# A change to a kernel

A Trainium2 kernel in raw Bass. Each change is traced through the code before it is run; then its result is given, and at the end why.

## The inputs

The reference program's inputs, by name, type and shape:

~~~text
r_uid: int32 [1024]
r_mid: int32 [1024]
r_cat: int32 [1024]
r_historical_mid: int32 [1024, 200]
r_historical_cat: int32 [1024, 200]
r_mask: int32 [1024, 200]
L0_rec_user_table: float32 [100000, 64]
L0_rec_mat_table: float32 [1000000, 64]
L0_rec_cat_table: float32 [1000, 64]
L0_rec_lau_w1: float32 [512, 256]
L0_rec_lau_b1: float32 [256]
L0_rec_lau_w2: float32 [256, 128]
L0_rec_lau_b2: float32 [128]
L0_rec_lau_w3: float32 [128, 1]
L0_rec_lau_b3: float32 [1]
L0_rec_bn0_g: float32 [448]
L0_rec_bn0_b: float32 [448]
L0_rec_mlp_w1: float32 [448, 512]
L0_rec_mlp_b1: float32 [512]
L0_rec_bn1_g: float32 [512]
L0_rec_bn1_b: float32 [512]
L0_rec_mlp_w2: float32 [512, 256]
L0_rec_mlp_b2: float32 [256]
L0_rec_bn2_g: float32 [256]
L0_rec_bn2_b: float32 [256]
L0_rec_mlp_w3: float32 [256, 2]
L0_rec_mlp_b3: float32 [2]
~~~

## The kernel

This version passes the check below.

~~~python
from contextlib import ExitStack
import concourse.bass as bass
from concourse import mybir
F32 = mybir.dt.float32
I32 = mybir.dt.int32
F16 = mybir.dt.float16
BF16 = mybir.dt.bfloat16
ALU = mybir.AluOpType
ACT = mybir.ActivationFunctionType
AX = mybir.AxisListType
P = 128
B, T, E = 1024, 200, 64
F = 2 * E
GB = 16
U = P // GB
J = T // U
G = B // GB
RING = 4
NP = 2 * T
H1, H2 = 256, 128
C1 = H1 // P
WR = 4
PAIRS = GB // 2
K = 12
QUAD = 4
QUADS = [(j, min(QUAD, K - j)) for j in range(0, K, QUAD)]
CAT_AT = {1 + n: (j // QUAD, j, min(2, K - j)) for n, j in enumerate(range(0, K, 2))}
QUAD_AT = {2 * i: i for i in range(len(QUADS))}
PLAIN = [(j, min(QUAD, J - j)) for j in range(K, J, QUAD)]
TR_AT = {4: [QUADS[0], PLAIN[0]], 5: [QUADS[1], PLAIN[1]], 6: PLAIN[2:], 7: QUADS[2:]}
TR_ORDER = [chunk for q in sorted(TR_AT) for chunk in TR_AT[q]]
NCH = len(TR_ORDER)
BT = B // P
M1, M2, NO = 512, 256, 2
DX = 7 * E
EPS = 1e-5
NCAT = 1000
NC = -(-NCAT // P)
BIG = 2.0 ** 31
HALF = 512
def build(nc, ins, out):
    with ExitStack() as ctx:
        def sb(name, shape, dt=F32):
            return ctx.enter_context(nc.sbuf_tensor(name, shape, dt))
        def sem(name):
            return ctx.enter_context(nc.semaphore(name))
        w = {k[len("L0_rec_"):]: v for k, v in ins.items() if k.startswith("L0_rec_")}
        idx = sb("idx", [P, RING, 2, J], I32)
        hist = [sb(f"hist{s}", [P, J, F]) for s in range(RING)]
        histT = sb("histT", [P, 2, GB, T])
        h1T = sb("h1T", [P, 2, C1, NP])
        h2f = sb("h2f", [P, 2, NP])
        h2T = sb("h2T", [P, 2, 2, GB * T], F16)
        onehot = sb("onehot", [P, 2, NC, QUAD * P], BF16)
        catrow = sb("catrow", [P, QUAD * P], F16)
        catf = sb("catf", [P, K], F16)
        table = sb("table", [P, NC, 3, E], BF16)
        catid = sb("catid", [P, NC])
        cati = sb("cati", [P, NC], I32)
        identh = sb("identh", [P, P], F16)
        weff = sb("weff", [P, WR, 2, H1])
        wsum = sb("wsum", [P, J, 2, GB])
        xT = sb("xT", [P, 4, B])
        cbT = sb("cbT", [P, C1, B])
        cur_s = sb("cur_s", [P, RING, GB])
        cb_s = sb("cb_s", [P, RING, C1, GB])
        valid = sb("valid", [P, G, J])
        off = sb("off", [P, G, J])
        mraw = off[:, :, :].bitcast(I32)
        maskf = sb("maskf", [P, G, J])
        wmean = sb("wmean", [P, G, J])
        w1 = sb("w1", [P, 4, H1])
        wac = sb("wac", [P, H1])
        wbc = sb("wbc", [P, H1])
        w2 = sb("w2", [P, C1, H2])
        w2h = sb("w2h", [P, C1, H2])
        w3 = sb("w3", [P, 1])
        w3p = sb("w3p", [P, 3], BF16)
        w3r = sb("w3r", [P, 1])
        w3h = sb("w3h", [P, P])
        vec = sb("vec", [P, 8])
        b1v, b2v, b3v = vec[:, 0:2], vec[:, 2:3], vec[:, 3:4]
        b2f, b3f = vec[:, 4:5], vec[:, 5:6]
        onesP = sb("onesP", [P, P])
        neg1 = sb("neg1", [1, 1])
        ident = sb("ident", [P, P])
        same = sb("same", [P, P])
        blk = sb("blk", [P, GB])
        cidx = sb("cidx", [P, 3, BT], I32)
        cnt = sb("cnt", [P, G])
        rcnt = sb("rcnt", [P, G])
        s3 = sb("s3", [P, J])
        sc = sb("sc", [P, J])
        gm = sb("gm", [1, GB])
        scm = sb("scm", [P, J])
        ex = sb("ex", [P, J])
        pr = sb("pr", [P, J])
        mx = sb("mx", [P, 1])
        gmx = sb("gmx", [1, P])
        nmx = sb("nmx", [P, 1])
        rs = sb("rs", [P, 1])
        rden = sb("rden", [P, 1])
        w3m = sb("w3m", [P, M2 // P, NO])
        gb0 = sb("gb0", [P, 2, 4])
        gb1 = sb("gb1", [P, 3, M1 // P])
        gb2 = sb("gb2", [P, 3, M2 // P])
        b3m = sb("b3m", [P, NO])
        st = sb("st", [P, 4, 2, 6])
        mv = sb("mv", [P, 4, 2])
        bs = sb("bs", [P, 7, 4])
        outs = sb("outs", [P, BT, NO])
        h2w = h2T[:, :, :, :].rearrange("p s a n -> p (s a n)").bitcast(F32)
        W0 = GB * T
        curg = h2w[:, W0:W0 + BT * F].rearrange("p (k f) -> p k f", k=BT)
        userg = h2w[:, W0 + BT * F:W0 + BT * (F + E)].rearrange("p (k f) -> p k f", k=BT)
        tabf = histT[:, 1, :, :].rearrange("p b n -> p (b n)")[:, 0:NC * E].rearrange("p (c e) -> p c e", c=NC)
        mlpw = onehot[:, :, :, :].rearrange("p a c n -> p (a c n)").bitcast(F32)
        w1m = mlpw[:, 0:4 * M1].rearrange("p (c n) -> p c n", c=4)
        w2m = mlpw[:, 4 * M1:4 * M1 + (M1 // P) * M2].rearrange("p (c n) -> p c n", n=M2)
        y1 = h2w[:, 0:4 * B].rearrange("p (c n) -> p c n", c=4)
        y2 = histT[:, :, :, :].rearrange("p a b n -> p (a b n)")[:, 0:2 * B].rearrange("p (c n) -> p c n", c=2)
        ps = [ctx.enter_context(nc.psum_tensor(f"ps{i}", [P, 512], F32)) for i in range(8)]
        l1_ps = ps[0:2]
        l2_ps = ps[2]
        tr_ps = ps[3:5]
        row_ps = ps[6]
        cat_ps = ps[7]
        s_ps = ps[5][:, 0:3 * J]
        nmx_ps = ps[5][:, 80:81]
        den_ps = ps[5][:, 81:82]
        sum_ps = ps[5][:, 96:128]
        mx_ps = ps[5][0:1, P:2 * P]
        gathered = [sem(f"gathered{s}") for s in range(RING)]
        idx_ready = [sem(f"idx_ready{s}") for s in range(RING)]
        hist_free = sem("hist_free")
        gather_begun = sem("gather_begun")
        load_begun = sem("load_begun")
        weights_ready = sem("weights_ready")
        mlp_ready = sem("mlp_ready")
        mask_ready = sem("mask_ready")
        table_ready = sem("table_ready")
        cidx_ready = sem("cidx_ready")
        cur_ready = sem("cur_ready")
        consts0 = sem("consts0")
        consts = sem("consts")
        setup_dve = sem("setup_dve")
        setup_pe = sem("setup_pe")
        tr_done = sem("tr_done")
        tr_out = sem("tr_out")
        catf_ready = sem("catf_ready")
        row_done = sem("row_done")
        row_out = sem("row_out")
        onehot_ready = sem("onehot_ready")
        cat_done = sem("cat_done")
        cat_out = sem("cat_out")
        cur_out = sem("cur_out")
        weff_ready = sem("weff_ready")
        l1_done = sem("l1_done")
        h1_ready = sem("h1_ready")
        l2_done = sem("l2_done")
        h2_ready = sem("h2_ready")
        h2_split = sem("h2_split")
        l3_done = sem("l3_done")
        parts_added = sem("parts_added")
        biased = sem("biased")
        masked = sem("masked")
        mx_ready = sem("mx_ready")
        mxt_done = sem("mxt_done")
        gm_ready = sem("gm_ready")
        gmx_ready = sem("gmx_ready")
        nmx_done = sem("nmx_done")
        nmx_ready = sem("nmx_ready")
        exp_done = sem("exp_done")
        den_done = sem("den_done")
        rden_ready = sem("rden_ready")
        pr_ready = sem("pr_ready")
        wsum_ready = sem("wsum_ready")
        sums_out = sem("sums_out")
        bn_dve = sem("bn_dve")
        mlp_pe = sem("mlp_pe")
        mlp_act = sem("mlp_act")
        out_ready = sem("out_ready")
        var_ready = sem("var_ready")
        root_ready = sem("root_ready")
        stored = sem("stored")
        setup_dve_chain = sem("dve_chain")
        mid_v = ins["r_historical_mid"].rearrange("b (u j) -> (b u) j", u=U)
        cat_v = ins["r_historical_cat"].rearrange("b (u j) -> (b u) j", u=U)
        mask_v = ins["r_mask"].rearrange("(g b) (u j) -> (b u) g j", g=G, u=U)
        def columns(half, q):
            return half.rearrange("p (j b u) -> p b j u", j=J, u=U)[:, 2 * q:2 * q + 2, :, :]
        NCAT2 = len(CAT_AT)
        NG = 2 * J - K
        NWD = 6
        NMD = 15
        block = ctx.enter_context(nc.Block())
        @block.sync
        def _(sp):
            for k, n in enumerate(("r_mid", "r_cat", "r_uid")):
                sp.dma_start(cidx[:, k, :], ins[n].rearrange("(p k) -> p k", k=BT)).then_inc(cidx_ready, 16)
            for s in range(RING):
                sp.dma_start(idx[:, s, 0, :], mid_v[s * P:(s + 1) * P, :]).then_inc(idx_ready[s], 16)
                sp.dma_start(idx[:, s, 1, :], cat_v[s * P:(s + 1) * P, :]).then_inc(idx_ready[s], 16)
            sp.dma_start(w1[:, :, :], w["lau_w1"].rearrange("(c p) n -> p c n", p=P)).then_inc(weights_ready, 16)
            sp.dma_start(w2[:, :, :], w["lau_w2"].rearrange("(c p) n -> p c n", p=P)).then_inc(weights_ready, 16)
            sp.dma_start(w3[:, :], w["lau_w3"]).then_inc(weights_ready, 16)
            sp.dma_start(b1v, w["lau_b1"].rearrange("(c p) -> p c", p=P), allow_slow_non_contiguous=True).then_inc(weights_ready, 16)
            sp.dma_start(b2v, w["lau_b2"].rearrange("(p a) -> p a", a=1)).then_inc(weights_ready, 16)
            sp.dma_start(b3v, w["lau_b3"].rearrange("(a n) -> a n", a=1).broadcast_to([P, 1])).then_inc(weights_ready, 16)
            full = NCAT // P * P
            sp.dma_start(tabf[:, 0:NC - 1, :], w["cat_table"][0:full, :].rearrange("(c p) e -> p c e", p=P)).then_inc(table_ready, 16)
            sp.dma_start(tabf[0:NCAT - full, NC - 1, :], w["cat_table"][full:NCAT, :]).then_inc(table_ready, 16)
            sp.dma_start(mraw, mask_v).then_inc(mask_ready, 16)
            sp.dma_start(w3m[:, :, :], w["mlp_w3"].rearrange("(c p) n -> p c n", p=P)).then_inc(mlp_ready, 16)
            for k, n in enumerate(("bn0_g", "bn0_b")):
                sp.dma_start(gb0[0:E, k, 0:1], w[n][0:E].rearrange("(p a) -> p a", a=1)).then_inc(mlp_ready, 16)
                sp.dma_start(gb0[:, k, 1:4], w[n][E:DX].rearrange("(c p) -> p c", p=P), allow_slow_non_contiguous=True).then_inc(mlp_ready, 16)
            for k, n in enumerate(("bn1_g", "bn1_b", "mlp_b1")):
                sp.dma_start(gb1[:, k, :], w[n].rearrange("(c p) -> p c", p=P), allow_slow_non_contiguous=True).then_inc(mlp_ready, 16)
            for k, n in enumerate(("bn2_g", "bn2_b", "mlp_b2")):
                sp.dma_start(gb2[:, k, :], w[n].rearrange("(c p) -> p c", p=P), allow_slow_non_contiguous=True).then_inc(mlp_ready, 16)
            sp.dma_start(b3m[:, :], w["mlp_b3"].rearrange("(a n) -> a n", a=1).broadcast_to([P, NO])).then_inc(mlp_ready, 16)
            with sp.Fori(1, G // RING) as it:
                for s in range(RING):
                    sp.wait_ge(gathered[s], it * (NG * 16))
                    sp.sem_inc(load_begun, 1)
                    sp.wait_ge(catf_ready, it * RING + (s - RING + 1))
                    row = it * (RING * P) + s * P
                    sp.dma_start(idx[:, s, 0, :], mid_v[bass.ds(row, P), :]).then_inc(idx_ready[s], 16)
                    sp.dma_start(idx[:, s, 1, :], cat_v[bass.ds(row, P), :]).then_inc(idx_ready[s], 16)
            sp.wait_ge(cat_done, G * NCAT2)
            sp.dma_start(w1m[0:E, 0, :], w["mlp_w1"][0:E, :]).then_inc(mlp_ready, 16)
            sp.dma_start(w1m[:, 1:4, :], w["mlp_w1"][E:DX, :].rearrange("(c p) n -> p c n", p=P)).then_inc(mlp_ready, 16)
            sp.dma_start(w2m[:, :, :], w["mlp_w2"].rearrange("(c p) n -> p c n", p=P)).then_inc(mlp_ready, 16)
            sp.wait_ge(out_ready, 1)
            sp.dma_start(out.rearrange("(p k) n -> p k n", k=BT), outs[:, :, :]).then_inc(stored, 16)
            sp.wait_ge(stored, 16)
        @block.gpsimd
        def _(pool):
            def gather(dst, table, col, done):
                nc.gpsimd.indirect_dma_start(out=dst, out_offset=None, in_=table,
                                             in_offset=bass.IndirectOffsetOnAxis(ap=col, axis=0)).then_inc(done, 16)
            nc.gpsimd.memset(onesP[:, :], 1.0).then_inc(consts0, 1)
            nc.gpsimd.memset(neg1[:, :], -1.0).then_inc(consts0, 1)
            nc.gpsimd.iota(cati[:, :], pattern=[[P, NC]], base=0, channel_multiplier=1).then_inc(consts, 1)
            pool.wait_ge(cidx_ready, 48)
            for k in range(BT):
                gather(curg[:, k, 0:E], w["mat_table"], cidx[:, 0, k:k + 1], cur_ready)
                gather(curg[:, k, E:F], w["cat_table"], cidx[:, 1, k:k + 1], cur_ready)
                gather(userg[:, k, :], w["user_table"], cidx[:, 2, k:k + 1], cur_ready)
            pool.wait_ge(consts0, 2)
            nc.gpsimd.affine_select(out=ident[:, :], in_=onesP[:, :], compare_op=ALU.is_equal, fill=0.0, base=0,
                                    pattern=[[-1, P]], channel_multiplier=1).then_inc(consts0, 1)
            sv = same[:, :].rearrange("p (b u) -> p b u", u=U)
            ov = onesP[:, :].rearrange("p (b u) -> p b u", u=U)
            nc.gpsimd.affine_select(out=sv, in_=ov, compare_op=ALU.is_ge, fill=0.0, base=0,
                                    pattern=[[-U, GB], [0, U]], channel_multiplier=1).then_inc(consts0, 1)
            nc.gpsimd.affine_select(out=blk[:, :], in_=onesP[:, 0:GB], compare_op=ALU.is_ge, fill=0.0, base=0,
                                    pattern=[[-U, GB]], channel_multiplier=1).then_inc(consts0, 1)
            pool.wait_ge(consts0, 5)
            nc.gpsimd.affine_select(out=sv, in_=sv, compare_op=ALU.is_ge, fill=0.0, base=U - 1,
                                    pattern=[[U, GB], [0, U]], channel_multiplier=-1).then_inc(consts, 1)
            nc.gpsimd.affine_select(out=blk[:, :], in_=blk[:, :], compare_op=ALU.is_ge, fill=0.0, base=U - 1,
                                    pattern=[[U, GB]], channel_multiplier=-1).then_inc(consts, 1)
            with pool.Fori(0, G // RING) as it:
                for s in range(RING):
                    pool.wait_ge(idx_ready[s], it * 32 + 32)
                    pool.wait_ge(hist_free, it * RING + (s + 1))
                    pool.sem_inc(gather_begun, 1)
                    for j in range(J):
                        gather(hist[s][:, j, 0:E], w["mat_table"], idx[:, s, 0, j:j + 1], gathered[s])
                        if j >= K:
                            gather(hist[s][:, j, E:F], w["cat_table"], idx[:, s, 1, j:j + 1], gathered[s])
        @block.tensor
        def _(pe):
            mm = nc.tensor.matmul
            pe.sem_inc(hist_free, RING)
            pe.wait_ge(cur_ready, 3 * BT * 16)
            pe.wait_ge(consts0, 5)
            for k in range(BT):
                nc.tensor.transpose(ps[k // 4][:, (k % 4) * P:(k % 4 + 1) * P], curg[:, k, :], ident[:, :])
                t = nc.tensor.transpose(ps[2 + k // 4][0:E, (k % 4) * P:(k % 4 + 1) * P], userg[:, k, :], ident[:, :])
            t.then_inc(setup_pe, 1)
            pe.wait_ge(setup_dve, 1)
            for c in range(C1):
                mm(ps[4][:, 0:1], w2h[:, c, :], onesP[:, 0:1], start=(c == 0), stop=(c == C1 - 1))
            mm(ps[5][:, 0:1], w3h[:, :], onesP[:, 0:1], start=True, stop=True)
            pe.wait_ge(consts, 3)
            mm(ps[5][:, 64:64 + G], same[:, :], cnt[:, :], start=True, stop=True).then_inc(setup_pe, 1)
            pe.wait_ge(setup_dve, 2)
            for c in range(C1):
                for h in range(2):
                    t = mm(ps[2 * c + h][:, :], wac[:, c * P:(c + 1) * P], xT[:, 1, h * HALF:(h + 1) * HALF],
                           start=True, stop=True)
            t.then_inc(setup_pe, 1)
            pe.wait_ge(setup_dve, 3)
            def transpose_chunk(it, s, chunk):
                g = it * RING + s
                k = TR_ORDER.index(chunk)
                n = g * NCH + k
                if k == 0:
                    pe.wait_ge(gathered[s], it * (NG * 16) + NG * 16)
                if not (type(n) is int and n < 2):
                    pe.wait_ge(tr_out, n - 1)
                j0, nj = chunk
                if j0 < K:
                    pe.wait_ge(cat_out, g * NCAT2 + (j0 + nj + 1) // 2)
                for j in range(nj):
                    t = nc.tensor.transpose(tr_ps[(s * NCH + k) % 2][:, j * P:(j + 1) * P], hist[s][:, j0 + j, :], ident[:, :])
                t.then_inc(tr_done, 1)
            def spread_categories(g, i):
                if i == 0:
                    pe.wait_ge(catf_ready, g + 1)
                n = g * len(QUADS) + i
                if not (type(n) is int and n < 1):
                    pe.wait_ge(row_out, n)
                j0, nj = QUADS[i]
                for j in range(nj):
                    t = mm(row_ps[:, j * P:(j + 1) * P], catf[:, j0 + j:j0 + j + 1].broadcast_to([P, P]), identh[:, :],
                           start=True, stop=True)
                t.then_inc(row_done, 1)
            def category_rows(g, s, q):
                i, j0, nj = CAT_AT[q]
                n = g * NCAT2 + j0 // 2
                pe.wait_ge(onehot_ready, g * len(QUADS) + (i + 1))
                if not (type(n) is int and n < 1):
                    pe.wait_ge(cat_out, n)
                slot = (s * len(QUADS) + i) % 2
                for j in range(nj):
                    col = (j0 + j - i * QUAD) * P
                    for c in range(NC):
                        t = mm(cat_ps[:, j * 3 * E:(j + 1) * 3 * E], onehot[:, slot, c, col:col + P],
                               table[:, c, :, :].rearrange("p s e -> p (s e)"), start=(c == 0), stop=(c == NC - 1))
                t.then_inc(cat_done, 1)
            def layer2(n, q):
                pe.wait_ge(h1_ready, n * 2 + 2)
                if not (type(n) is int and n < 1):
                    pe.wait_ge(h2_ready, n)
                for c in range(C1):
                    t = mm(l2_ps[:, 0:NP], w2h[:, c, :], h1T[:, q % 2, c, :], start=(c == 0), stop=(c == C1 - 1))
                t.then_inc(l2_done, 1)
            def scores(b, bs_):
                pe.wait_ge(h2_split, b * PAIRS + PAIRS)
                if not (type(b) is int and b < 1):
                    pe.wait_ge(sums_out, b)
                for j in range(J):
                    for part in range(2):
                        t = mm(s_ps[:, 3 * j:3 * j + 3], h2T[:, bs_ % 2, part, j * P:(j + 1) * P], w3p[:, :],
                               start=(part == 0), stop=(part == 1))
                t.then_inc(l3_done, 1)
            def step(it, s, tr, main, back):
                g = it * RING + s
                for q in range(PAIRS):
                    if tr and q in QUAD_AT:
                        spread_categories(g, QUAD_AT[q])
                    if main:
                        n = (g - 1) * PAIRS + q
                        if q == 0:
                            pe.wait_ge(tr_out, g * NCH)
                        pe.wait_ge(weff_ready, n + 1)
                        for c in range(C1):
                            if not (type(n) is int and n < 1):
                                pe.wait_ge(h1_ready, n * 2 + (c - 1))
                            for r in range(2):
                                t = mm(l1_ps[c][:, r * T:(r + 1) * T], weff[:, q % WR, r, c * P:(c + 1) * P],
                                       histT[:, (s + 1) % 2, 2 * q + r, :], start=True, stop=True)
                            t.then_inc(l1_done, 1)
                    if tr and q == PAIRS - 1:
                        for chunk in TR_AT[q]:
                            transpose_chunk(it, s, chunk)
                    if q == 0 and back:
                        layer2((g - 1) * PAIRS - 1, PAIRS - 1)
                    if q > 0 and main:
                        layer2((g - 1) * PAIRS + q - 1, q - 1)
                    if back and q == 2:
                        pe.wait_ge(mx_ready, g - 1)
                        nc.tensor.transpose(mx_ps, mx[:, :], ident[:, :]).then_inc(mxt_done, 1)
                    if back and q == 3:
                        pe.wait_ge(gmx_ready, g - 1)
                        mm(nmx_ps, gmx[0:1, :], neg1[:, :], start=True, stop=True).then_inc(nmx_done, 1)
                    if back and q == 4:
                        pe.wait_ge(exp_done, g - 1)
                        mm(den_ps, same[:, :], rs[:, :], start=True, stop=True).then_inc(den_done, 1)
                    if back and q == 5:
                        pe.wait_ge(wsum_ready, g - 1)
                        for j in range(J):
                            t = mm(sum_ps, hist[(s + 2) % RING][:, j, :], wsum[:, j, :, :].rearrange("p k b -> p (k b)"),
                                   start=(j == 0), stop=(j == J - 1))
                        t.then_inc(hist_free, 1)
                    if tr and q in CAT_AT:
                        category_rows(g, s, q)
                    if tr and q in TR_AT and q < PAIRS - 1:
                        for chunk in TR_AT[q]:
                            transpose_chunk(it, s, chunk)
                    if back and q == 1:
                        scores(g - 2, s)
            for s in range(RING):
                step(0, s, True, s >= 1, s >= 2)
            with pe.Fori(1, G // RING) as it:
                for s in range(RING):
                    step(it, s, True, True, True)
            step(G // RING, 0, False, True, True)
            step(G // RING, 1, False, False, True)
            pe.wait_ge(mlp_ready, NMD * 16)
            pe.wait_ge(bn_dve, 1)
            for c in range(4):
                for h in range(2):
                    for k in range(4):
                        kp = E if k == 0 else P
                        t = mm(ps[2 * c + h][:, :], w1m[0:kp, k, c * P:(c + 1) * P], xT[0:kp, k, h * HALF:(h + 1) * HALF],
                               start=(k == 0), stop=(k == 3))
                    t.then_inc(mlp_pe, 1)
            pe.wait_ge(bn_dve, 2)
            for c in range(2):
                for h in range(2):
                    for k in range(4):
                        t = mm(ps[2 * c + h][:, :], w2m[:, k, c * P:(c + 1) * P], y1[:, k, h * HALF:(h + 1) * HALF],
                               start=(k == 0), stop=(k == 3))
                    t.then_inc(mlp_pe, 1)
            pe.wait_ge(bn_dve, 3)
            yv = y2.rearrange("p c (b k) -> p c k b", k=BT)
            for k in range(BT):
                for c in range(2):
                    t = mm(ps[4][:, k * NO:(k + 1) * NO], yv[:, c, k, :], w3m[:, c, :], start=(c == 0), stop=(c == 1))
            t.then_inc(mlp_pe, 1)
        @block.scalar
        def _(act):
            def step(it, s, tr, main, back):
                g = it * RING + s
                ms = (s - 1) % RING
                for q in range(PAIRS):
                    if tr and q in QUAD_AT:
                        n = g * len(QUADS) + QUAD_AT[q]
                        nj = QUADS[QUAD_AT[q]][1]
                        act.wait_ge(row_done, n + 1)
                        if not (type(n) is int and n < 1):
                            act.wait_ge(onehot_ready, n)
                        nc.scalar.activation(catrow[:, 0:nj * P], row_ps[:, 0:nj * P], ACT.Identity).then_inc(row_out, 1)
                    if main:
                        n = (g - 1) * PAIRS + q
                        if q == 0:
                            act.wait_ge(cur_out, g)
                        if not (type(n) is int and n < 2):
                            act.wait_ge(l2_done, n - 1)
                        for c in range(C1):
                            act.wait_ge(l1_done, n * 2 + (c + 1))
                            for r in range(2):
                                a = nc.scalar.activation(h1T[:, q % 2, c, r * T:(r + 1) * T],
                                                         l1_ps[c][:, r * T:(r + 1) * T], ACT.Tanh,
                                                         bias=cb_s[:, ms, c, 2 * q + r:2 * q + r + 1], scale=0.5)
                            a.then_inc(h1_ready, 1)
                    if q == 0 and back:
                        tanh2((g - 1) * PAIRS - 1, s, PAIRS - 1)
                    if q > 0 and main:
                        if q == 1 and back and not (type(g) is int and g < 3):
                            act.wait_ge(l3_done, g - 2)
                        tanh2((g - 1) * PAIRS + q - 1, s + 1, q - 1)
                    if back and q == 3:
                        act.wait_ge(nmx_ready, g - 1)
                        nc.scalar.activation(ex[:, :], scm[:, :], ACT.Exp, bias=nmx[:, :],
                                             accum_out=rs[:, :]).then_inc(exp_done, 1)
            def tanh2(n, hs, q):
                act.wait_ge(l2_done, n + 1)
                if not (type(n) is int and n < 2):
                    act.wait_ge(h2_split, n - 1)
                nc.scalar.activation(h2f[:, q % 2, :], l2_ps[:, 0:NP], ACT.Tanh, bias=b2f, scale=0.5)
                nc.scalar.activation(columns(h2T[:, hs % 2, 0, :], q), l2_ps[:, 0:NP].rearrange("p (b j u) -> p b j u", b=2, u=U),
                                     ACT.Tanh, bias=b2f, scale=0.5).then_inc(h2_ready, 1)
            act.wait_ge(setup_dve, 3)
            for s in range(RING):
                step(0, s, True, s >= 1, s >= 2)
            with act.Fori(1, G // RING) as it:
                for s in range(RING):
                    step(it, s, True, True, True)
            step(G // RING, 0, False, True, True)
            step(G // RING, 1, False, False, True)
            def root(which, n):
                act.wait_ge(var_ready, which + 1)
                nc.scalar.activation(bs[:, 5, 0:n], bs[:, 4, 0:n], ACT.Sqrt).then_inc(root_ready, 1)
            act.wait_ge(mlp_ready, NMD * 16)
            root(0, 4)
            for c in range(4):
                for h in range(2):
                    act.wait_ge(mlp_pe, 2 * c + h + 1)
                    nc.scalar.activation(y1[:, c, h * HALF:(h + 1) * HALF], ps[2 * c + h][:, :], ACT.Identity,
                                         bias=gb1[:, 2, c:c + 1]).then_inc(mlp_act, 1)
            root(1, 4)
            for c in range(2):
                for h in range(2):
                    act.wait_ge(mlp_pe, 8 + 2 * c + h + 1)
                    nc.scalar.activation(y2[:, c, h * HALF:(h + 1) * HALF], ps[2 * c + h][:, :], ACT.Identity,
                                         bias=gb2[:, 2, c:c + 1]).then_inc(mlp_act, 1)
            root(2, 2)
        @block.vector
        def _(dve):
            v = nc.vector
            chain = [0]
            order = setup_dve_chain
            def link(i):
                chain[0] += 1
                i.then_inc(order, 1)
                dve.wait_ge(order, chain[0])
            link(v.memset(table[:, NC - 1, :, :], 0.0))
            dve.wait_ge(table_ready, 32)
            for c0, c1, kp in ((0, NC - 1, P), (NC - 1, NC, NCAT - (NC - 1) * P)):
                rest = tabf[0:kp, c0:c1, :]
                for part in range(3):
                    link(v.tensor_copy(table[0:kp, c0:c1, part, :], rest))
                    if part < 2:
                        link(v.tensor_tensor(rest, rest, table[0:kp, c0:c1, part, :], ALU.subtract))
            dve.wait_ge(consts0, 5)
            v.tensor_copy(identh[:, :], ident[:, :])
            dve.wait_ge(consts, 1)
            link(v.tensor_copy(catid[:, :], cati[:, :]))
            dve.wait_ge(weights_ready, NWD * 16)
            dve.wait_ge(consts0, 2)
            v.tensor_scalar(w2h[:, :, :], w2[:, :, :], 0.5, None, ALU.mult)
            v.tensor_scalar(w3h[:, :], onesP[:, :], w3[:, 0:1], 0.5, ALU.mult, ALU.mult)
            link(v.tensor_scalar(w3r[:, :], w3[:, :], 0.5, None, ALU.mult))
            for part in range(3):
                link(v.tensor_copy(w3p[:, part:part + 1], w3r[:, :]))
                if part < 2:
                    link(v.tensor_tensor(w3r[:, :], w3r[:, :], w3p[:, part:part + 1], ALU.subtract))
            v.tensor_tensor(wac[:, :], w1[:, 0, :], w1[:, 2, :], ALU.add)
            v.tensor_tensor(wbc[:, :], w1[:, 1, :], w1[:, 2, :], ALU.subtract)
            dve.wait_ge(mask_ready, 16)
            v.tensor_scalar(valid[:, :, :], mraw, 1.0, None, ALU.is_equal)
            link(v.tensor_copy(maskf[:, :, :], mraw))
            v.tensor_scalar(off[:, :, :], valid[:, :, :], -1.0, BIG, ALU.add, ALU.mult)
            v.tensor_reduce(cnt[:, :], maskf[:, :, :], AX.X, ALU.add).then_inc(setup_dve, 1)
            dve.wait_ge(setup_pe, 1)
            for h in range(2):
                xv = xT[:, 1, :].rearrange("p (b k) -> p k b", k=BT)[:, 4 * h:4 * h + 4, :]
                uv = xT[0:E, 0, :].rearrange("p (b k) -> p k b", k=BT)[:, 4 * h:4 * h + 4, :]
                v.tensor_copy(xv, ps[h][:, :].rearrange("p (k b) -> p k b", k=4))
                i = v.tensor_copy(uv, ps[2 + h][0:E, :].rearrange("p (k b) -> p k b", k=4))
            i.then_inc(setup_dve, 1)
            dve.wait_ge(setup_pe, 2)
            link(v.tensor_copy(rcnt[:, :], ps[5][:, 64:64 + G]))
            link(v.reciprocal(rcnt[:, :], rcnt[:, :]))
            v.tensor_tensor(wmean[:, :, :], maskf[:, :, :], rcnt[:, :].unsqueeze(2).broadcast_to([P, G, J]), ALU.mult)
            v.tensor_scalar(b2f, ps[4][:, 0:1], b2v, 0.5, ALU.add, ALU.mult)
            v.tensor_scalar(b3f, ps[5][:, 0:1], b3v, None, ALU.add)
            v.tensor_scalar(vec[:, 6:8], b1v, 0.5, None, ALU.mult).then_inc(order, 1)
            chain[0] += 1
            dve.wait_ge(order, chain[0])
            dve.wait_ge(setup_pe, 3)
            for c in range(C1):
                for h in range(2):
                    i = v.tensor_scalar(cbT[:, c, h * HALF:(h + 1) * HALF], ps[2 * c + h][:, :], 0.5, vec[:, 6 + c:7 + c],
                                        ALU.mult, ALU.add)
            i.then_inc(setup_dve, 1)
            dve.wait_ge(setup_dve, 3)
            two = [(nj + 1) // 2 for _, nj in QUADS]
            CAT_TAIL = {i: sum((two * 2)[len(two) + i - 1:len(two)]) for i in range(2)}
            def effective(n, cs, q):
                if not (type(n) is int and n < WR):
                    dve.wait_ge(l1_done, n * 2 - 2 * (WR - 1))
                for r in range(2):
                    i = v.scalar_tensor_tensor(weff[:, q % WR, r, :], w1[:, 3, :], cur_s[:, cs % RING, 2 * q + r:2 * q + r + 1],
                                               wbc[:, :], ALU.mult, ALU.add)
                i.then_inc(weff_ready, 1)
            def split(n, hs, q):
                dve.wait_ge(h2_ready, n + 1)
                v.tensor_tensor(columns(h2T[:, hs % 2, 1, :], q), h2f[:, q % 2, :].rearrange("p (b j u) -> p b j u", b=2, u=U),
                                columns(h2T[:, hs % 2, 0, :], q), ALU.subtract).then_inc(h2_split, 1)
            def step(it, s, tr, main, back):
                g = it * RING + s
                for q in range(PAIRS):
                    if tr and q == 0:
                        if not type(it) is int:
                            dve.wait_ge(h1_ready, (g - RING + 1) * (2 * PAIRS))
                        v.tensor_scalar(cur_s[:, s, :], xT[:, 1, bass.ds(g * GB, GB)], 1.0, None, ALU.mult)
                        v.tensor_scalar(cb_s[:, s, :, :], cbT[:, :, bass.ds(g * GB, GB)], 1.0, None,
                                        ALU.mult).then_inc(cur_out, 1)
                        if type(it) is int and s == 0:
                            dve.wait_ge(cur_out, 1)
                            effective(0, 0, 0)
                            effective(1, 0, 1)
                    if tr and q == 0:
                        dve.wait_ge(idx_ready[s], it * 32 + 32)
                        if not (type(g) is int and g < 1):
                            dve.wait_ge(row_done, g * len(QUADS))
                        v.tensor_copy(catf[:, :], idx[:, s, 1, 0:K]).then_inc(catf_ready, 1)
                    if main and q < PAIRS - 2:
                        effective((g - 1) * PAIRS + q + 2, s - 1, q + 2)
                    if main and q >= PAIRS - 2 and tr:
                        if q == PAIRS - 2:
                            dve.wait_ge(cur_out, g + 1)
                        effective(g * PAIRS + q - (PAIRS - 2), s, q - (PAIRS - 2))
                    if tr and q in QUAD_AT:
                        i = QUAD_AT[q]
                        n = g * len(QUADS) + i
                        slot, nj = (s * len(QUADS) + i) % 2, QUADS[i][1]
                        dve.wait_ge(row_out, n + 1)
                        if not (type(n) is int and n < 2):
                            dve.wait_ge(cat_done, g * NCAT2 + (2 * (i - 2) + 2 if i >= 2 else -CAT_TAIL[i]))
                        for c in range(NC):
                            h = v.tensor_scalar(onehot[:, slot, c, 0:nj * P], catrow[:, 0:nj * P], catid[:, c:c + 1], None,
                                                ALU.is_equal)
                        h.then_inc(onehot_ready, 1)
                    if back and q == 2:
                        dve.wait_ge(mxt_done, g - 1)
                        v.tensor_reduce(gm[:, :], mx_ps.rearrange("p (b u) -> p b u", u=U), AX.X, ALU.max).then_inc(gm_ready, 1)
                        dve.wait_ge(gm_ready, g - 1)
                        v.tensor_copy(gmx[:, :].rearrange("p (b u) -> p b u", u=U),
                                      gm[:, :].unsqueeze(2).broadcast_to([1, GB, U])).then_inc(gmx_ready, 1)
                    if back and q == 3:
                        dve.wait_ge(nmx_done, g - 1)
                        v.tensor_copy(nmx[:, :], nmx_ps).then_inc(nmx_ready, 1)
                        v.tensor_tensor(wsum[:, :, 1, :],
                                        wmean[:, bass.ds(g - 2, 1), :].rearrange("p a j -> p (a j)").unsqueeze(2).broadcast_to([P, J, GB]),
                                        blk[:, :].unsqueeze(1).broadcast_to([P, J, GB]), ALU.mult)
                    if back and q == 4:
                        dve.wait_ge(den_done, g - 1)
                        v.reciprocal(rden[:, :], den_ps).then_inc(rden_ready, 1)
                        dve.wait_ge(rden_ready, g - 1)
                        v.scalar_tensor_tensor(pr[:, :], ex[:, :], rden[:, 0:1],
                                               maskf[:, bass.ds(g - 2, 1), :].rearrange("p a j -> p (a j)"),
                                               ALU.mult, ALU.mult).then_inc(pr_ready, 1)
                        dve.wait_ge(pr_ready, g - 1)
                        v.tensor_tensor(wsum[:, :, 0, :], pr[:, :].unsqueeze(2).broadcast_to([P, J, GB]),
                                        blk[:, :].unsqueeze(1).broadcast_to([P, J, GB]), ALU.mult).then_inc(wsum_ready, 1)
                    if tr and q in CAT_AT:
                        i, j0, nj = CAT_AT[q]
                        dve.wait_ge(cat_done, g * NCAT2 + (j0 // 2 + 1))
                        if q == 1 and not type(it) is int:
                            dve.wait_ge(hist_free, g + 1)
                        v.tensor_reduce(hist[s][:, j0:j0 + nj, E:F],
                                        cat_ps[:, 0:nj * 3 * E].rearrange("p (j s e) -> p j e s", j=nj, s=3), AX.X,
                                        ALU.add).then_inc(cat_out, 1)
                    if back and q == 5:
                        dve.wait_ge(hist_free, RING + g - 1)
                        v.tensor_scalar(xT[:, 2:4, bass.ds((g - 2) * GB, GB)],
                                        sum_ps.rearrange("p (k b) -> p k b", k=2), 1.0, None, ALU.mult).then_inc(sums_out, 1)
                    for chunk in TR_AT[q] if tr and q in TR_AT else []:
                        k = TR_ORDER.index(chunk)
                        dve.wait_ge(tr_done, g * NCH + (k + 1))
                        if k == 0 and not (type(g) is int and g < 2):
                            dve.wait_ge(l1_done, (g - 1) * (2 * PAIRS))
                        j0, nj = chunk
                        dst = histT[:, s % 2, :, :].rearrange("p b (j u) -> p j b u", u=U)[:, j0:j0 + nj, :, :]
                        src = tr_ps[(s * NCH + k) % 2][:, 0:nj * P].rearrange("p (j b u) -> p j b u", j=nj, u=U)
                        v.tensor_copy(dst, src).then_inc(tr_out, 1)
                    if q == 0 and back:
                        split((g - 1) * PAIRS - 1, s, PAIRS - 1)
                    if q > 0 and main:
                        split((g - 1) * PAIRS + q - 1, s + 1, q - 1)
                    if back and q == 1:
                        m = g - 2
                        dve.wait_ge(l3_done, g - 1)
                        v.tensor_reduce(s3[:, :], s_ps.rearrange("p (j w) -> p j w", w=3), AX.X, ALU.add).then_inc(parts_added, 1)
                        dve.wait_ge(parts_added, g - 1)
                        v.scalar_tensor_tensor(sc[:, :], s3[:, :], b3f, valid[:, bass.ds(m, 1), :].rearrange("p a j -> p (a j)"),
                                               ALU.add, ALU.mult).then_inc(biased, 1)
                        dve.wait_ge(biased, g - 1)
                        v.tensor_tensor(scm[:, :], sc[:, :], off[:, bass.ds(m, 1), :].rearrange("p a j -> p (a j)"),
                                        ALU.add).then_inc(masked, 1)
                        dve.wait_ge(masked, g - 1)
                        v.tensor_reduce(mx[:, :], scm[:, :], AX.X, ALU.max).then_inc(mx_ready, 1)
            for s in range(RING):
                step(0, s, True, s >= 1, s >= 2)
            with dve.Fori(1, G // RING) as it:
                for s in range(RING):
                    step(it, s, True, True, True)
            step(G // RING, 0, False, True, True)
            step(G // RING, 1, False, False, True)
            dve.wait_ge(sums_out, G)
            def norm_scale(which, x, parts, gb):
                n = len(parts)
                link(v.memset(mv[:, :, :], 1.0))
                for c, kp in enumerate(parts):
                    for h in range(2):
                        i = v.bn_stats(st[0:kp, c, h, :], x[0:kp, c, h * HALF:(h + 1) * HALF])
                link(i)
                for c, kp in enumerate(parts):
                    i = v.bn_aggr(mv[0:kp, c, :], st[0:kp, c, :, :].rearrange("p h s -> p (h s)"))
                link(i)
                v.tensor_scalar(bs[:, 4, 0:n], mv[:, 0:n, 1], EPS, None, ALU.add).then_inc(var_ready, 1)
                dve.wait_ge(root_ready, which + 1)
                link(v.reciprocal(bs[:, 0, 0:n], bs[:, 5, 0:n]))
                link(v.tensor_tensor(bs[:, 6, 0:n], bs[:, 0, 0:n], bs[:, 0, 0:n], ALU.mult))
                link(v.tensor_tensor(bs[:, 6, 0:n], bs[:, 6, 0:n], bs[:, 4, 0:n], ALU.mult))
                link(v.tensor_scalar(bs[:, 6, 0:n], bs[:, 6, 0:n], -0.5, 1.5, ALU.mult, ALU.add))
                link(v.tensor_tensor(bs[:, 0, 0:n], bs[:, 0, 0:n], bs[:, 6, 0:n], ALU.mult))
                link(v.tensor_tensor(bs[:, 1, 0:n], bs[:, 0, 0:n], gb[:, 0, 0:n], ALU.mult))
                link(v.tensor_tensor(bs[:, 2, 0:n], mv[:, 0:n, 0], bs[:, 1, 0:n], ALU.mult))
                link(v.tensor_tensor(bs[:, 3, 0:n], gb[:, 1, 0:n], bs[:, 2, 0:n], ALU.subtract))
            dve.wait_ge(mlp_ready, NMD * 16)
            link(v.memset(gb0[E:P, :, 0:1], 1.0))
            norm_scale(0, xT, [E, P, P, P], gb0)
            for c, kp in enumerate([E, P, P, P]):
                i = v.tensor_scalar(xT[0:kp, c, :], xT[0:kp, c, :], bs[0:kp, 1, c:c + 1], bs[0:kp, 3, c:c + 1],
                                    ALU.mult, ALU.add)
            i.then_inc(bn_dve, 1)
            for which, (y, n, got, gb) in enumerate(((y1, 4, 8, gb1), (y2, 2, 12, gb2)), 1):
                dve.wait_ge(mlp_act, got)
                norm_scale(which, y, [P] * n, gb)
                for c in range(n):
                    i = v.tensor_scalar(y[:, c, :], y[:, c, :], bs[:, 1, c:c + 1], bs[:, 3, c:c + 1], ALU.mult, ALU.add)
                link(i)
                for c in range(n):
                    i = v.scalar_tensor_tensor(y[:, c, :], y[:, c, :], 0.1, y[:, c, :], ALU.mult, ALU.max)
                i.then_inc(bn_dve, 1)
            dve.wait_ge(mlp_pe, 13)
            v.tensor_tensor(outs[:, :, :], ps[4][:, 0:BT * NO].rearrange("p (k n) -> p k n", n=NO),
                            b3m[:, :].unsqueeze(1).broadcast_to([P, BT, NO]), ALU.add).then_inc(out_ready, 1)
_INS=["r_uid","r_mid","r_cat","r_historical_mid","r_historical_cat","r_mask"]+["L0_rec_"+x for x in "user_table mat_table cat_table lau_w1 lau_b1 lau_w2 lau_b2 lau_w3 lau_b3 bn0_g bn0_b mlp_w1 mlp_b1 bn1_g bn1_b mlp_w2 mlp_b2 bn2_g bn2_b mlp_w3 mlp_b3".split()]
def kernel(**inputs):
    import numpy as _np
    import concourse.bacc as _bacc
    from concourse import mybir as _mybir
    from concourse.bass_utils import run_bass_kernel_spmd as _run
    nc = _bacc.Bacc("TRN2", target_bir_lowering=False, num_devices=1)
    arrays, aps = {}, {}
    for name in _INS:
        a = _np.ascontiguousarray(inputs[name])
        arrays[f"in_{name}_dram"] = a
        aps[name]=nc.dram_tensor(f"in_{name}_dram", a.shape, _mybir.dt.from_np(a.dtype), kind="ExternalInput").ap()
    out = nc.dram_tensor("out_0_dram", (1024,2), _mybir.dt.float32, kind="ExternalOutput").ap()
    build(nc, aps, out)
    r = _run(nc, [arrays], core_ids=[0])
    return r.results[0]["out_0_dram"]
~~~

## The check

Each version is built for the chip and then run in the instruction-level simulator with its race detector on. The run must end, and the outputs must be finite and agree with the reference within bounds. A version can fail by a data race, a semaphore race, a deadlock, NaN or inf, wrong values, a read of memory that it has not written, or a refusal by the build. The simulator fills memory that was never written with NaN and refuses most reads of bytes that still belong to an earlier tile. The race detector takes semaphore waits and drains, with what follows from them, as order. Queue order serves between TensorE's matmuls and transposes, except in the row-tile case below; on another engine it does not order a compute instruction's write after an earlier compute instruction's read, whatever the distance. It also counts as data races, when nothing orders them, two engines on one PSUM bank and 32-partition quadrant, reads included; two matmuls from different row tiles of one tiling mode into one bank and quadrant; and two Pool instructions in which different Q7 cores both read or both write the same 16 partitions, the cores being counted from each operand's start partition. A wait on an engine's compute instruction covers its earlier compute instructions. Most reads of SBUF or PSUM bytes last written under another tensor's name are refused, padding included.

## Change 1, to the kernel above

~~~diff
--- before.py
+++ after.py
@@ -28,6 +28,7 @@
 QUAD_AT = {2 * i: i for i in range(len(QUADS))}
 PLAIN = [(j, min(QUAD, J - j)) for j in range(K, J, QUAD)]
 TR_AT = {4: [QUADS[0], PLAIN[0]], 5: [QUADS[1], PLAIN[1]], 6: PLAIN[2:], 7: QUADS[2:]}
+SUM_FROM = 5
 TR_ORDER = [chunk for q in sorted(TR_AT) for chunk in TR_AT[q]]
 NCH = len(TR_ORDER)
 BT = B // P
@@ -319,7 +320,7 @@
                     t = mm(row_ps[:, j * P:(j + 1) * P], catf[:, j0 + j:j0 + j + 1].broadcast_to([P, P]), identh[:, :],
                            start=True, stop=True)
                 t.then_inc(row_done, 1)
-            def category_rows(g, s, q):
+            def category_rows(g, s, q, between):
                 i, j0, nj = CAT_AT[q]
                 n = g * NCAT2 + j0 // 2
                 pe.wait_ge(onehot_ready, g * len(QUADS) + (i + 1))
@@ -331,14 +332,19 @@
                     for c in range(NC):
                         t = mm(cat_ps[:, j * 3 * E:(j + 1) * 3 * E], onehot[:, slot, c, col:col + P],
                                table[:, c, :, :].rearrange("p s e -> p (s e)"), start=(c == 0), stop=(c == NC - 1))
+                        if c % 4 == 3 and c < NC - 1:
+                            between(q)
                 t.then_inc(cat_done, 1)
-            def layer2(n, q):
+            def layer2(n, q, at, between):
                 pe.wait_ge(h1_ready, n * 2 + 2)
                 if not (type(n) is int and n < 1):
                     pe.wait_ge(h2_ready, n)
                 for c in range(C1):
                     t = mm(l2_ps[:, 0:NP], w2h[:, c, :], h1T[:, q % 2, c, :], start=(c == 0), stop=(c == C1 - 1))
+                    if c == 0:
+                        between(at)
                 t.then_inc(l2_done, 1)
+                between(at)
             def scores(b, bs_):
                 pe.wait_ge(h2_split, b * PAIRS + PAIRS)
                 if not (type(b) is int and b < 1):
@@ -348,11 +354,21 @@
                         t = mm(s_ps[:, 3 * j:3 * j + 3], h2T[:, bs_ % 2, part, j * P:(j + 1) * P], w3p[:, :],
                                start=(part == 0), stop=(part == 1))
                 t.then_inc(l3_done, 1)
+            def sum_tile(g, s, j):
+                if j == 0:
+                    pe.wait_ge(wsum_ready, g - 1)
+                t = mm(sum_ps, hist[(s + 2) % RING][:, j, :], wsum[:, j, :, :].rearrange("p k b -> p (k b)"),
+                       start=(j == 0), stop=(j == J - 1), skip_group_check=True)
+                if j == J - 1:
+                    t.then_inc(hist_free, 1)
             def step(it, s, tr, main, back):
                 g = it * RING + s
+                tiles = iter(range(J))
+                def between(q, n=1):
+                    if back and q >= SUM_FROM:
+                        for _, j in zip(range(n), tiles):
+                            sum_tile(g, s, j)
                 for q in range(PAIRS):
-                    if tr and q in QUAD_AT:
-                        spread_categories(g, QUAD_AT[q])
                     if main:
                         n = (g - 1) * PAIRS + q
                         if q == 0:
@@ -364,14 +380,19 @@
                             for r in range(2):
                                 t = mm(l1_ps[c][:, r * T:(r + 1) * T], weff[:, q % WR, r, c * P:(c + 1) * P],
                                        histT[:, (s + 1) % 2, 2 * q + r, :], start=True, stop=True)
+                                if r == 0:
+                                    between(q)
                             t.then_inc(l1_done, 1)
+                            between(q)
+                    if tr and q in QUAD_AT:
+                        spread_categories(g, QUAD_AT[q])
                     if tr and q == PAIRS - 1:
                         for chunk in TR_AT[q]:
                             transpose_chunk(it, s, chunk)
                     if q == 0 and back:
-                        layer2((g - 1) * PAIRS - 1, PAIRS - 1)
+                        layer2((g - 1) * PAIRS - 1, PAIRS - 1, q, between)
                     if q > 0 and main:
-                        layer2((g - 1) * PAIRS + q - 1, q - 1)
+                        layer2((g - 1) * PAIRS + q - 1, q - 1, q, between)
                     if back and q == 2:
                         pe.wait_ge(mx_ready, g - 1)
                         nc.tensor.transpose(mx_ps, mx[:, :], ident[:, :]).then_inc(mxt_done, 1)
@@ -381,14 +402,10 @@
                     if back and q == 4:
                         pe.wait_ge(exp_done, g - 1)
                         mm(den_ps, same[:, :], rs[:, :], start=True, stop=True).then_inc(den_done, 1)
-                    if back and q == 5:
-                        pe.wait_ge(wsum_ready, g - 1)
-                        for j in range(J):
-                            t = mm(sum_ps, hist[(s + 2) % RING][:, j, :], wsum[:, j, :, :].rearrange("p k b -> p (k b)"),
-                                   start=(j == 0), stop=(j == J - 1))
-                        t.then_inc(hist_free, 1)
                     if tr and q in CAT_AT:
-                        category_rows(g, s, q)
+                        category_rows(g, s, q, between)
+                    if q == PAIRS - 1:
+                        between(q, J)
                     if tr and q in TR_AT and q < PAIRS - 1:
                         for chunk in TR_AT[q]:
                             transpose_chunk(it, s, chunk)
@@ -568,6 +585,11 @@
                 g = it * RING + s
                 for q in range(PAIRS):
                     if tr and q == 0:
+                        dve.wait_ge(idx_ready[s], it * 32 + 32)
+                        if not (type(g) is int and g < 1):
+                            dve.wait_ge(row_done, g * len(QUADS))
+                        v.tensor_copy(catf[:, :], idx[:, s, 1, 0:K]).then_inc(catf_ready, 1)
+                    if tr and q == 0:
                         if not type(it) is int:
                             dve.wait_ge(h1_ready, (g - RING + 1) * (2 * PAIRS))
                         v.tensor_scalar(cur_s[:, s, :], xT[:, 1, bass.ds(g * GB, GB)], 1.0, None, ALU.mult)
@@ -577,11 +599,6 @@
                             dve.wait_ge(cur_out, 1)
                             effective(0, 0, 0)
                             effective(1, 0, 1)
-                    if tr and q == 0:
-                        dve.wait_ge(idx_ready[s], it * 32 + 32)
-                        if not (type(g) is int and g < 1):
-                            dve.wait_ge(row_done, g * len(QUADS))
-                        v.tensor_copy(catf[:, :], idx[:, s, 1, 0:K]).then_inc(catf_ready, 1)
                     if main and q < PAIRS - 2:
                         effective((g - 1) * PAIRS + q + 2, s - 1, q + 2)
                     if main and q >= PAIRS - 2 and tr:
@@ -629,10 +646,6 @@
                         v.tensor_reduce(hist[s][:, j0:j0 + nj, E:F],
                                         cat_ps[:, 0:nj * 3 * E].rearrange("p (j s e) -> p j e s", j=nj, s=3), AX.X,
                                         ALU.add).then_inc(cat_out, 1)
-                    if back and q == 5:
-                        dve.wait_ge(hist_free, RING + g - 1)
-                        v.tensor_scalar(xT[:, 2:4, bass.ds((g - 2) * GB, GB)],
-                                        sum_ps.rearrange("p (k b) -> p k b", k=2), 1.0, None, ALU.mult).then_inc(sums_out, 1)
                     for chunk in TR_AT[q] if tr and q in TR_AT else []:
                         k = TR_ORDER.index(chunk)
                         dve.wait_ge(tr_done, g * NCH + (k + 1))
@@ -642,10 +655,10 @@
                         dst = histT[:, s % 2, :, :].rearrange("p b (j u) -> p j b u", u=U)[:, j0:j0 + nj, :, :]
                         src = tr_ps[(s * NCH + k) % 2][:, 0:nj * P].rearrange("p (j b u) -> p j b u", j=nj, u=U)
                         v.tensor_copy(dst, src).then_inc(tr_out, 1)
-                    if q == 0 and back:
-                        split((g - 1) * PAIRS - 1, s, PAIRS - 1)
-                    if q > 0 and main:
-                        split((g - 1) * PAIRS + q - 1, s + 1, q - 1)
+                    if q < 2 and back:
+                        split((g - 1) * PAIRS - 2 + q, s, PAIRS - 2 + q)
+                    if q >= 2 and main:
+                        split((g - 1) * PAIRS + q - 2, s + 1, q - 2)
                     if back and q == 1:
                         m = g - 2
                         dve.wait_ge(l3_done, g - 1)
@@ -658,6 +671,10 @@
                                         ALU.add).then_inc(masked, 1)
                         dve.wait_ge(masked, g - 1)
                         v.tensor_reduce(mx[:, :], scm[:, :], AX.X, ALU.max).then_inc(mx_ready, 1)
+                    if back and q == PAIRS - 1:
+                        dve.wait_ge(hist_free, RING + g - 1)
+                        v.tensor_scalar(xT[:, 2:4, bass.ds((g - 2) * GB, GB)],
+                                        sum_ps.rearrange("p (k b) -> p k b", k=2), 1.0, None, ALU.mult).then_inc(sums_out, 1)
             for s in range(RING):
                 step(0, s, True, s >= 1, s >= 2)
             with dve.Fori(1, G // RING) as it:
~~~

### Trace

1. Hunks in order.
   - `SUM_FROM = 5`: a constant.
   - `category_rows`: gains `between(q)` inside the `c` loop (bank 7).
   - `layer2`: gains `between(at)` after `c == 0` and after the increment (bank 2).
   - `sum_tile`: one `sum_ps` matmul (bank 5, columns 96:128), with `wsum_ready` waited at `j == 0` and `hist_free` incremented at `j == J - 1`.
   - PE `step`: an iterator over J = 25 tiles; `spread_categories` moves behind layer 1; the q == 5 sum block goes; `between(q, J)` is added at q = 7.
   - DVE `step`: the `catf` copy moves ahead of the `cur_s` copies; the `sum_ps` read moves from q == 5 to the end of q == 7; `split` runs one q later.

2. Are 25 tiles issued exactly once? `zip(range(n), tiles)` pulls from `range` first, so an exhausted range does not swallow a tile. In a middle step, q = 5 gives 4 calls in layer 1, 2 in `layer2` and 2 in `category_rows` (NC = 8, only c = 3 qualifies, for two j), which is 8. q = 6 gives 8 more. q = 7 gives 4 + 2, making 22, and `between(q, J)` issues the last 3. In `step(16, 0)` there are no categories, so 6 + 6 + 6 = 18 and the drain takes 7. In `step(16, 1)` the drain takes all 25. With `back` false nothing is issued. The `hist_free` count per back step stays 1.

3. Are the increments still on the intended matmuls? `sum_tile` has its own `t`. In layer 1 `between(q)` runs after r = 0, then r = 1 sets `t` before `t.then_inc(l1_done, 1)`. In `category_rows` and `layer2` `t` is likewise local, and the `n=1` parameter of `between` does not touch the step's `n`. Each increment lands on its own last matmul.

4. Does spreading the sum break its accumulation? Only j = 0 has `start`, which clears bits over bank 5. The other bank 5 writers in a step are `scores` (q = 1), `mx_ps` (q = 2), `nmx_ps` (q = 3) and `den_ps` (q = 4). Between q = 5 and q = 7 the PE writes only banks 0, 1, 2, 3, 4, 6 and 7 besides. The Trainium skill states in its PSUM page that a first matmul clears the bits of its own 2 KiB bank only, so `layer2`'s start in bank 2 or the category start in bank 7 leaves the sum alone, and the reverse holds for the half-open bank 2 and bank 7 groups.

5. Can DVE touch bank 5 while the sum is open? `s_ps`, `mx_ps`, `nmx_ps` and `den_ps` are read at q = 1 to 4, all before the `wsum_ready` increment, and the first tile does `pe.wait_ge(wsum_ready, g - 1)`. The next DVE access is the `sum_ps` read behind `dve.wait_ge(hist_free, RING + g - 1)`. At g = 2 that is 5, the initial 4 plus step 2's last tile. The next PE write to the bank is `scores` at step g + 1, which waits `sums_out` for g - 1; step g's read raises it to g - 1.

6. The removed q == 5 wait: what did it protect? `wsum` is rewritten at q = 3 and q = 4 of the next step, and `pr` with it; DVE waits for the same `hist_free` value at q = 7, which still precedes them. Pool's refill of slot (s + 2) % 4 waits `hist_free` at g + 3, reached only by step g's last tile. The reads of `hist` are covered.

7. Could the `wsum_ready` wait inside q = 5 layer 1 deadlock, since it precedes `l1_done`? DVE produces `wsum` at q = 4. It needs `den_done` (PE q = 4), which needs `exp_done` (ACT q = 3). Before it, DVE runs `effective` for pair q + 2 = 6, which needs `l1_done` only up to pair 3 inclusive, and a one-hot that needs `row_out` from ACT q = 4, fed by PE q = 4. Nothing there comes from PE q = 5.

8. Could the move of `spread_categories` deadlock? ACT at an even q first waits `row_done`, then does its tanh. PE layer 1 of pair n waits `h1_ready` at 2n - 1 and 2n, both from pair n - 1, which ACT finished one q earlier. So PE completes layer 1, then spreads, and ACT proceeds. Layer 1 also needs `weff_ready` n + 1, produced two q earlier, and at q = 0 `tr_out`, from the previous step. No cycle.

9. Do the delayed splits cover every pair with the right slot? Step g = 1 does pairs 0 to 5 at q = 2 to 7. Step 2 does 6 and 7 at q = 0 and 1, with `hs = s`, the same parity the tanh used (`s + 1` a step earlier). In step 64 q = 0 and 1 give 502 and 503, q = 2 to 7 give 504 to 509; step 65 gives 510 and 511. All 512 appear, and the `h2f` index q % 2 matches that of `tanh2`.

10. Does the delay overwrite `h2f` or stall ACT? `tanh2(n)` waits `h2_split` n - 1, so split n - 2 is done before its slot is rewritten. At ACT q, n is (g-1)*8 + q - 1; split n - 2 is DVE's work at q - 1. For g = 2, q = 1: `tanh2(8)` needs 7, meaning split 6, from DVE q = 0, which needs `h2_ready` 7 from the prior step. It advances.

11. Does `scores` at PE q = 1 still get all splits? It waits (g - 1)*8; the last split runs at DVE q = 1 before DVE's own `l3_done` wait. Ahead of it DVE needs `cat_done` from PE q = 1, issued before `scores`; `layer2` there needs ACT's q = 0 tanh, which needs PE q = 0's layer 2. Splits of the new batch write the other `h2T` slot after `h2_ready`, whose ACT side waited `l3_done` g - 2 at q = 1.

12. DVE q = 7 now blocks on PE's final tile. PE q = 7 needs: `weff_ready` from DVE q = 5, `tr_out` for chunk 4 (DVE q = 6), `cat_out` from q = 6, `h1_ready` and `h2_ready` from ACT q = 6. DVE has already done its own `effective`, transpose copy and split at q = 7, so no circle closes.

13. The moved `catf` copy keeps its `idx_ready` and `row_done` waits; `row_done` g * 3 comes from the previous step. Only its position relative to the `cur_s` copies differs, and neither touches the other's bytes. The `cur_s` copies still follow their `h1_ready` wait.

14. `skip_group_check=True` is a builder argument whose definition is not printed; the operands themselves are those of the old block and stay legal. At the end, `dve.wait_ge(sums_out, G)` gets 64 increments from g = 2 to 65.

15. Weighing: no fault was found. The riskiest new access is the long-open group in bank 5; it is closed by `pe.wait_ge(wsum_ready, g - 1)` before it and by the `hist_free` and `sums_out` waits after it. The remaining doubt is the group check. The forecast is a pass.

Verdict before the run: it passes the check (chance of passing: 90 in 100).

### Result

The version passed the check.

## Why change 1 passed

A near version deadlocked:

~~~text
DeadlockException: Deadlock detected!
simulate(): machine quiescent with 25 timeline(s) still parked — deadlock:
  core 0 I-1175: parked on SemWait { wait: SyncWait { sync_type: semaphore, id: 150, ant_name: Some("wsum_ready"), wait_mode: sem_ge_imm, wait_value: Some(1), wait_reg: None }, receive_overhead_ns: 29 }
  core 0 I-252: parked on SemWait { wait: SyncWait { sync_type: semaphore, id: 108, ant_name: Some("hist_free"), wait_mode: sem_ge_reg, wait_value: None, wait_reg: Some("Pool_tmp_249") }, receive_overhead_ns: 8 }
[cut]
~~~

From that version to this one:

~~~diff
--- before.py
+++ after.py
@@ -336,5 +336,5 @@
                             between(q)
                 t.then_inc(cat_done, 1)
-            def layer2(n, q, between):
+            def layer2(n, q, at, between):
                 pe.wait_ge(h1_ready, n * 2 + 2)
                 if not (type(n) is int and n < 1):
@@ -343,7 +343,7 @@
                     t = mm(l2_ps[:, 0:NP], w2h[:, c, :], h1T[:, q % 2, c, :], start=(c == 0), stop=(c == C1 - 1))
                     if c == 0:
-                        between(q + 1)
+                        between(at)
                 t.then_inc(l2_done, 1)
-                between(q + 1)
+                between(at)
             def scores(b, bs_):
                 pe.wait_ge(h2_split, b * PAIRS + PAIRS)
@@ -391,7 +391,7 @@
                             transpose_chunk(it, s, chunk)
                     if q == 0 and back:
-                        layer2((g - 1) * PAIRS - 1, PAIRS - 1, between)
+                        layer2((g - 1) * PAIRS - 1, PAIRS - 1, q, between)
                     if q > 0 and main:
-                        layer2((g - 1) * PAIRS + q - 1, q - 1, between)
+                        layer2((g - 1) * PAIRS + q - 1, q - 1, q, between)
                     if back and q == 2:
                         pe.wait_ge(mx_ready, g - 1)
~~~

The place that could most easily break is the pair left over from the previous step. At q = 0 a back step calls `layer2` with pair argument `PAIRS - 1` = 7, while the step's own position is 0. In this version the position travels separately: `layer2((g - 1) * PAIRS - 1, PAIRS - 1, q, between)` and `between(at)` give `between(0)`. The guard `if back and q >= SUM_FROM` then issues no tile.

The near version called `between(q + 1)`. For the calls with q > 0 that equals the step's q. For the call at q = 0 it is 8, which passes the guard, so tile 0 runs `pe.wait_ge(wsum_ready, g - 1)`. In the first back step, g = 2, that is a wait for 1, which matches I-1175 parked on `wsum_ready` with value 1.

DVE increments `wsum_ready` for that step only at q = 4, after `den_done`, which the parked PE issues later at q = 4. Pool's wait on `hist_free` (I-252) is likely a consequence: no sum finishes, so no slot is freed. The rule comes from the code: an in-order engine must not wait for a result that needs its own later instruction.

From q = 5 on, the tiles follow the PE's `den_done` work, and the `wsum_ready`, `hist_free` and `sums_out` waits order the sum's use of bank 5.

On a chip. No chip run of this version is shown, and a pass in the simulator leaves that open.

The trace in hindsight. The forecast was right. Steps 2 and 7 carry it, but neither tests the `layer2` call at q = 0, whose `at` of 0 keeps tiles out; that was the main risk.

Step 4: "writes only banks 0, 1, 2, 3, 4, 6 and 7" for q = 5 to 7; bank 6 is not written there, since `QUAD_AT` holds 0, 2 and 4.

Step 7: "up to pair 3 inclusive"; pair 6 waits for `l1_done` 6 within the batch, so pairs 0 to 2.

Step 8: "ACT at an even q first waits `row_done`" holds for q = 0, 2 and 4 only, since `QUAD_AT` has no 6; and "produced two q earlier" leaves out the first two pairs of batch 0, which DVE makes at q = 0 of step 0. The conclusion stands.

Step 9: "(`s + 1` a step earlier)" holds for pair 6 only; pair 7's tanh runs in the same step with `s`. The parity is right.

The pass settles the doubt of steps 14 and 15 about the group check.

To carry over. When work is interleaved through a callback gated on loop position, check the position passed at every call site, especially a carried-over call whose item index differs from the current position. Then check that the first wait it can issue does not depend on a later instruction of the same engine.
